# A change to a kernel

A Trainium2 kernel in raw Bass. Each change is traced through the code before it is run; then its result is given, and at the end why.

## The inputs

From the reference program:

~~~python
kernel_name = 'mk_seq_postln_d1_jaxref_r8_a51fd0'
~~~

The reference program's inputs, by name, type and shape:

~~~text
L0_attn_x: float32 [4, 1024, 128]
L0_attn_w_aq: float32 [128, 8, 128]
L0_attn_w_ak: float32 [128, 8, 128]
L0_attn_w_av: float32 [128, 8, 128]
L0_attn_w_ao: float32 [8, 128, 128]
L0_ffn_w1_w: float32 [512, 128]
L0_ffn_w1_s: float32 [512]
L0_ffn_w2_w: float32 [512, 128]
L0_ffn_w2_s: float32 [512]
L0_ffn_h1_w: float32 [512, 512]
L0_ffn_h1_s: float32 [512]
L0_ffn_h2_w: float32 [512, 512]
L0_ffn_h2_s: float32 [512]
L0_ffn_w3_w: float32 [128, 512]
L0_ffn_w3_s: float32 [128]
~~~

## The kernel

This version passes the check below. Parts that the changes do not touch are left out, as marked.

~~~python
from contextlib import ExitStack
import concourse.bass as bass
import numpy as np
from concourse import mybir
F32 = mybir.dt.float32
F32R = mybir.dt.float32r
BF16 = mybir.dt.bfloat16
I32 = mybir.dt.int32
ACT = mybir.ActivationFunctionType
ALU = mybir.AluOpType
AX = mybir.AxisListType
B, T, M = 4, 1024, 128
H, D = 8, 128
HID = 512
P = 128
BANK = 512
HEADS = B * H
PAIRS_OF = H // 2
PAIRS = HEADS // 2
NI = T // P
CHUNKS = T // BANK
TOKENS = B * T
BLOCKS = TOKENS // P
HT = HID // P
EPS = 1e-5
FFN_AT = (0, HID, 2 * HID, (2 + HT) * HID, (2 + 2 * HT) * HID)
FFN_COLS = FFN_AT[4] + HT * M
# ... lines 28 to 31 left out
QK_STEP = (0, 0, 2, 2)
# ... lines 33 to 35 left out
V_STEP = (4, 5, 6, 6)
PV0_PIECES = {6: range(0, 2), 7: range(2, 4)}
PV1_PIECES = {1: range(0, 2), 2: range(2, 4), 3: range(4, 8)}
# ... lines 39 to 41 left out
FILLS_OF = [1 if i < 4 else 2 for i in range(NI)]
FIRST_FILL = [sum(FILLS_OF[:i]) for i in range(NI)]
NT = sum(FILLS_OF)
NQK, NV = len(QK_STEP), len(V_STEP)
PV_BANK = 7
def plan_banks():
    uses = {}
    last = dict.fromkeys(range(PV_BANK), 0)
    for off in range(2):
        for s in range(NI):
            ib, tile_off = (s + 2) % NI, off + (s + 2) // NI
            first = 2 * (ib % 2)
            lent = [bank for bank, free in ((1, LEND1), (3, LEND3)) if s in free]
            after = ([("t", off, FIRST_FILL[s] + k) for k in range(FILLS_OF[s])]
                     + [("qk", off + 1, j) for j in range(NQK) if QK_STEP[j] == s]
                     + [("v", 0, c) for c in range(NV) if V_STEP[c] == NI * off + s])
            for use in [("s", tile_off, ib)] + after:
                if use[0] == "s":
                    uses[use] = [first, first + 1] if ib >= 4 else [first]
                else:
                    uses[use] = [min([4, 5, 6] + lent, key=lambda b: last[b])]
                for bank in uses[use]:
                    last[bank] = len(uses)
    return uses
# ... lines 66 to 72 stand in the diff
    with ctx:
        def sem(name):
            return ctx.enter_context(nc.semaphore(name))
        rT = ctx.enter_context(nc.sbuf_tensor("rT", [P, TOKENS], F32))
        ident = ctx.enter_context(nc.sbuf_tensor("ident", [P, P], F32))
# ... lines 78 to 88 stand in the diff
    rope = sb("rope", [P, 2, T])
    ident_r = sb("ident_r", [P, P], F32R)
    mask_r = sb("mask_r", [P, P], F32R)
    w_stage = sb("w_stage", [P, 2, 4, P], F32R)
# ... lines 93 to 114 stand in the diff
    psum = ctx.enter_context(nc.psum_tensor("psum", [P, 8 * BANK], F32))
    score_ps = psum[:, :4 * BANK].rearrange("p (s h c) -> p s h c", s=2, h=2)
    pv_ps = psum[:, PV_BANK * BANK:]
    taken = {b for j in range(NQK) for b in USES["qk", 2, j]}
# ... lines 119 to 131 stand in the diff
    inv_ready = (sem("inv_ready"), NI)
    probs_ready = (sem("probs_ready"), NI)
    t_filled = (sem("t_filled"), NT)
    t_high = (sem("t_high"), NT)
    t_low = (sem("t_low"), NT)
    qk_projected = (sem("qk_projected"), NQK)
    cos_done = (sem("cos_done"), 4)
    sin_done = (sem("sin_done"), 4)
    rope_done = (sem("rope_done"), 4)
    rope_high = (sem("rope_high"), 4)
    rope_low = (sem("rope_low"), 4)
    v_projected = (sem("v_projected"), NV)
    v_high = (sem("v_high"), NV)
    v_low = (sem("v_low"), NV)
    pv_done = (sem("pv_done"), CHUNKS)
    pv_added = (sem("pv_added"), CHUNKS)
# ... lines 148 to 160 stand in the diff
        return head[0], head[1] + by
    def parity(head):
        return head[1] % 2
    def exists(head):
        n = number(head)
        return not isinstance(n, int) or 0 <= n < HEADS
    def wait_for(eng, signal, head, nth):
        semaphore, each = signal
        if exists(head):
            eng.wait_ge(semaphore, each * number(head) + nth + 1)
    def wait_for_pair(eng, signal, pair, nth):
        if not isinstance(pair, int) or pair >= 0:
            eng.wait_ge(signal[0], signal[1] * pair + nth + 1)
    def wait_for_swap(eng, head, tile):
        if exists(head):
            eng.wait_ge(swap_done[tile % 2][0], 64 * number(head) + 32 * (tile // 2 + 1))
    def earlier(head, nth, by, each):
        return step_on(head, (nth - by) // each), (nth - by) % each
    def run_pairs(eng, body):
        for s in range(NI):
            body((-1, 1), s, 0)
        for b in range(B):
            steps(b, 0, body)
            with eng.Fori(1, PAIRS_OF - (b == B - 1)) as hp:
                steps(b, hp, body)
        steps(B - 1, PAIRS_OF - 1, body)
        for s in range(NI):
            body((PAIRS, 0), s, B)
    def steps(b, hp, body):
        for off in range(2):
            for s in range(NI):
                body((PAIRS_OF * b + hp, off), s, b)
    def rope_tasks(head, s, steps):
        found = []
        for j in range(NQK):
            later, at = divmod(steps[j], NI)
            if at == s and exists(step_on(head, 1 - later)):
                found.append((step_on(head, 1 - later), j))
        return found
    def v_tasks(head, s):
        return [c for c in range(NV) if V_STEP[c] == NI * head[1] + s and exists(head)]
    def is_first(head):
# ... lines 203 to 208 stand in the diff
        return psum[:, USES[use][0] * BANK:(USES[use][0] + 1) * BANK]
    def wait_for_banks(pe, pair, *use):
        for b in USES[use]:
            at, back = ORDER.index(use), pair
            while True:
                at -= 1
                if at < 0:
                    at, back = len(ORDER) - 1, back - 1
                if isinstance(back, int) and back < -1:
                    break
                kind, off, nth = ORDER[at]
                if b not in USES[ORDER[at]] or not (pair_exists(back) if kind == "v" else exists((back, off))):
                    continue
                if kind == "v":
                    wait_for_pair(pe, v_low, back, nth)
                else:
                    signal = {"t": t_low, "qk": cos_done, "s": exp_done}[kind]
                    wait_for(pe, signal, (back, off), nth)
                break
    def split_products(out_ap, left, right, first, last):
        terms = ((0, 0), (0, 1), (1, 0))
        for i, (a, b) in enumerate(terms):
            ins = nc.tensor.matmul(out_ap, left[a], right[b], start=first and i == 0, stop=last and i == 2)
        return ins
# ... lines 233 to 248 stand in the diff
                first = isinstance(pair, int) and pair == 0
                def stage_for_values():
                    src = v_parts[:, :, :2 * P].bitcast(F32) if first else v_split[hp] if not dynamic else \
                        v_split[bass.ds(sp.snap(hp + 0), 1)].rearrange("o p k d -> p (o k) d")
                    wait_for_pair(sp, v_projected, pair - 1, NV - 1)
                    if first:
                        sp.wait_ge(vo_low, 1)
                    sp.dma_start(wv_stage[:].bitcast(F32), src).then_inc(wv_staged, 16)
                for q in range(2):
                    head = (pair, q)
                    src = qk_split[bass.ds(sp.snap(2 * hp + q), 1)].rearrange("o p k d -> p (o k) d") if dynamic else \
                        qk_split[2 * hp + q]
                    if not first:
                        wait_for(sp, qk_projected, step_on(head, -2), NQK - 1)
                        sp.dma_start(w_stage[:, q].bitcast(F32), src).then_inc(w_staged[q][0], 16)
                    if q == 0 and not first:
                        stage_for_values()
# ... lines 266 to 286 stand in the diff
        def _(pe):
            def scores(head, ib):
                wait_for(pe, rope_low, head, 1 if ib < 4 else 3)
                pair, off = head if ("s", head[1], ib) in USES else (head[0] - 1, head[1] + 2)
                wait_for_banks(pe, pair, "s", off, ib)
                q, k = ([qk[:, parity(head), which, part] for part in range(2)] for which in range(2))
                halves, half = score_halves(ib)
                for h in range(halves):
# ... lines 295 to 298 left out
                    if h == halves - 1:
                        nc.tensor.matmul(dst[:, half - P:], ident_r[:], mask_r[:], start=False, stop=False)
# ... lines 301 to 303 left out
            def transpose_probs(head, ib):
                wait_for(pe, probs_ready, head, ib)
                for f in range(FILLS_OF[ib]):
                    nth = FIRST_FILL[ib] + f
                    wait_for_banks(pe, head[0], "t", head[1], nth)
                    for jb in range(4 * f, min(4 * f + 4, ib + 1)):
                        last = nc.tensor.transpose(bank("t", head[1], nth)[:, (jb % 4) * P:(jb % 4 + 1) * P],
                                                   probs[:, ib % 4, jb * P:(jb + 1) * P], ident[:])
                    last.then_inc(t_filled[0], 1)
            def project_qk(running, nth):
# ... lines 314 to 320 stand in the diff
                batch_parity = number(head) // H % 2
                if isinstance(batch_parity, int):
                    x = x_moving[:, batch_parity].rearrange("p a t -> p (a t)")
                    x = [x[:, part * T + c * BANK:part * T + (c + 1) * BANK] for part in range(2)]
                else:
                    x = x_moving[:].rearrange("p b a t -> p (b a t)")
                    x = [x[:, bass.ds(batch_parity * (2 * T) + (part * T + c * BANK), BANK)] for part in range(2)]
                split_products(bank("qk", head[1], nth), (w[:, QH + 2 * which], w[:, QL + 2 * which]), x,
                               True, True).then_inc(qk_projected[0], 1)
            def project_v(pair, b, nth):
# ... lines 331 to 333 left out
                for i in range(2):
                    t0 = (2 * nth + i) * P
                    last = split_products(bank("v", 0, nth)[:, i * 2 * P:(i + 1) * 2 * P],
                                          [x_moving[:, b % 2, part, t0:t0 + P] for part in range(2)],
                                          (wv_stage[:, 0], wv_stage[:, 1]), True, True)
                last.then_inc(v_projected[0], 1)
            def attend(head, chunk, key_blocks):
                if key_blocks[0] == 0:
                    wait_for(pe, t_low, head, NT - 1 if chunk else 3)
                    pair = head[0] + head[1] // 2
                    wait_for_pair(pe, v_low, pair, NV - 1 if chunk else 1)
                    wait_for(pe, pv_added, *earlier(head, chunk, 1, CHUNKS))
                for jb in key_blocks:
                    i0 = max(0, jb * P - chunk * BANK)
                    last = split_products(pv_ps[:, i0:], [vals[:, part, jb, parity(head)] for part in range(2)],
                                          [pT[chunk][:, part, jb, i0:] for part in range(2)],
                                          jb == 0, jb == 4 * chunk + 3)
                if key_blocks[-1] == 4 * chunk + 3:
                    last.then_inc(pv_done[0], 1)
            def step(head, s, b):
                ahead = step_on(head, (s + 2) // NI)
                if before_first(head) and s == 1:
                    pe.wait_ge(vo_loaded, 32)
                    for h in range(H):
                        last = nc.tensor.matmul(vo_ps[:, h * P:(h + 1) * P], raw_w[:, 2, h * P:(h + 1) * P],
                                                raw_w[:, 3, h * P:(h + 1) * P], start=True, stop=True)
                    last.then_inc(vo_ready, 1)
                if before_first(head) and s == NI - 2:
                    pe.wait_ge(masks_ready, 1)
# ... lines 363 to 408 stand in the diff
                old_head, old = earlier(head, ib, 4, NI)
                wait_for(act, t_filled, old_head, FIRST_FILL[old] + FILLS_OF[old] - 1)
                width = (ib + 1) * P
                halves, half = score_halves(ib)
                nc.scalar.activation(probs[:, ib % 4, :width].rearrange("p (h c) -> p h c", h=halves),
                                     score_ps[:, ib % 2, :halves, :half], ACT.Exp,
                                     bias=neg_max[:, n:n + 1], accum_out=row_sum[:, n:n + 1]).then_inc(exp_done[0], 1)
            def transposed_high(head, ib):
                chunk = ib // 4
                if ib % 4 == 0:
                    wait_for(act, pv_done, step_on(head, -1), chunk)
                for f in range(FILLS_OF[ib]):
# ... lines 421 to 423 left out
                    nc.scalar.activation(
                        pT[chunk][:, 0, 4 * f:4 * f + n_blocks, (ib % 4) * P:(ib % 4 + 1) * P],
                        bank("t", head[1], nth)[:, :n_blocks * P].rearrange("p (j i) -> p j i", i=P),
                        ACT.Copy).then_inc(t_high[0], 1)
            def roped_high(head, j):
                which, c = ROPE_TILES[j]
                wait_for(act, rope_done, head, j)
                if j == 0:
                    wait_for(act, scores_ready, step_on(head, -2), NI - 1)
                nc.scalar.activation(qk[:, parity(head), which, 0, c * BANK:(c + 1) * BANK], swapped[:, j],
                                     ACT.Copy).then_inc(rope_high[0], 1)
            def values_high(pair, nth):
                wait_for_pair(act, v_projected, pair, nth)
                if nth == 0:
                    wait_for(act, pv_done, (pair, -1), 1)
                nc.scalar.activation(vals[:, 0, 2 * nth:2 * nth + 2].rearrange("p j q m -> p (j q m)"),
                                     bank("v", 0, nth), ACT.Copy).then_inc(v_high[0], 1)
# ... lines 441 to 460 stand in the diff
                if exists(ahead):
                    exponentiate(ahead, (s + 1) % NI)
                for target, j in rope_tasks(head, s, HIGH_STEP):
                    roped_high(target, j)
                if exists(head):
                    transposed_high(head, s)
                for c in v_tasks(head, s):
                    values_high(head[0], c)
            run_pairs(act, step)
        @block.vector
# ... lines 471 to 483 stand in the diff
                                               parts[:, :, QH].bitcast(F32), ALU.mult, ALU.subtract)
                dve.wait_ge(qk_high, 2 * nth + 2)
                nc.vector.tensor_tensor(parts[:, :, KL], raw_k, parts[:, :, KH].bitcast(F32),
                                        ALU.subtract).then_inc(qk_low, 1)
                if nth == 0:
# ... lines 489 to 495 stand in the diff
                halves, half = score_halves(ib)
                nc.vector.tensor_reduce(neg_max[:, n:n + 1], score_ps[:, ib % 2, :halves, :half], AX.XY, ALU.max,
                                        negate=True).then_inc(max_ready[0], 1)
            def inverse_sum(head, ib):
                n = parity(head) * NI + ib
                wait_for(dve, exp_done, head, ib)
                nc.vector.reciprocal(inv_sum[:, n:n + 1], row_sum[:, n:n + 1]).then_inc(inv_ready[0], 1)
            def transposed_low(head, ib):
                chunk = ib // 4
                for f in range(FILLS_OF[ib]):
                    nth = FIRST_FILL[ib] + f
                    n_blocks = min(4, ib + 1 - 4 * f)
                    high, low = (pT[chunk][:, part, 4 * f:4 * f + n_blocks, (ib % 4) * P:(ib % 4 + 1) * P]
                                 for part in range(2))
                    wait_for(dve, t_high, head, nth)
                    nc.vector.tensor_tensor(
                        low, bank("t", head[1], nth)[:, :n_blocks * P].rearrange("p (j i) -> p j i", i=P),
                        high.bitcast(F32), ALU.subtract).then_inc(t_low[0], 1)
# ... lines 514 to 524 stand in the diff
            def values_low(pair, nth):
                high, low = (vals[:, part, 2 * nth:2 * nth + 2].rearrange("p j q m -> p (j q m)") for part in range(2))
                wait_for_pair(dve, v_high, pair, nth)
                nc.vector.tensor_tensor(low, bank("v", 0, nth), high.bitcast(F32),
                                        ALU.subtract).then_inc(v_low[0], 1)
            def add_head(head, chunk):
                if not exists(head):
                    return
                col = number(head) // H * T + chunk * BANK
                acc = rT[:, bass.ds(col, BANK)] if not isinstance(col, int) else rT[:, col:col + BANK]
                if is_first(head):
                    dve.wait_ge(r_zero, 1)
                wait_for(dve, pv_done, head, chunk)
# ... lines 538 to 552 stand in the diff
                    negative_max(step_on(head, (s + 2) // NI), (s + 2) % NI)
                if s == ADD0_STEP:
                    add_head(step_on(head, -1), 0)
                if s == ADD1_STEP:
                    add_head(step_on(head, -1), 1)
                if exists(head):
                    transposed_low(head, s)
                for target, j in rope_tasks(head, s, QK_STEP):
                    rope_products(target, j)
                for c in v_tasks(head, s):
                    values_low(head[0], c)
            run_pairs(dve, step)
        @block.gpsimd
# ... lines 566 to 572 stand in the diff
                pool.sem_inc(pool_passed, 1)
                p = probs[:, ib % 4, :(ib + 1) * P]
                nc.gpsimd.tensor_scalar(p, p, inv_sum[:, n:n + 1], 1.0, ALU.mult, ALU.mult).then_inc(probs_ready[0], 1)
            def rope_sum(head, j):
                wait_for_swap(pool, head, j)
                wait_for(pool, cos_done, head, j)
                nc.gpsimd.tensor_tensor(swapped[:, j], by_cos[:, j], swapped[:, j], ALU.add).then_inc(rope_done[0], 1)
            def roped_low(head, j):
                which, c = ROPE_TILES[j]
                high, low = (qk[:, parity(head), which, part, c * BANK:(c + 1) * BANK] for part in range(2))
                wait_for(pool, rope_high, head, j)
                nc.gpsimd.tensor_tensor(low, swapped[:, j], high.bitcast(F32), ALU.subtract).then_inc(rope_low[0], 1)
            def step(head, s, b):
                ahead = step_on(head, (s + 1) // NI)
                if exists(ahead):
                    normalize(ahead, (s + 1) % NI)
# ... lines 589 to 593 left out
def feed_forward(nc, ctx, sem, rT, ident, raw, ffn_loaded, x_tok, scales_in, out):
    def sb(name, shape, dt=F32):
        return ctx.enter_context(nc.sbuf_tensor(name, shape, dt))
    TWO = TOKENS // (2 * BANK)
    PER = BANK // P
    F1, F2, G1, G2, F3 = FFN_AT
# ... lines 600 to 603 left out
    w = sb("w", [P, 2, FFN_COLS], F32R)
    scales = sb("scales", [P, 4 * HT + 1])
    y = sb("y", [P, BLOCKS, M])
    r_stage = sb("r_stage", [P, 2, BANK])
    y_norm = sb("y_norm", [P, 2, PER, M])
    yT = sb("yT", [P, 2, 2, BANK], F32R)
    hid = sb("hid", [P, 2, 2, 2, HT, BANK], F32R)
    gate = sb("gate", [P, 2, BANK])
    value = sb("value", [P, 4, BANK])
    outT = sb("outT", [P, 2, BANK])
    norms = []
    for i in range(2):
        norms.append({name: sb(f"{name}{i}", [P, 2 * PER] + more) for name, more in (
            ("stats", [6]), ("mean_var", [2]), ("var", []), ("work", []), ("rstd", []), ("shift", []))})
    ps = ctx.enter_context(nc.psum_tensor("ps", [P, 2, HT, BANK], F32))
# ... lines 619 to 621 left out
        (sem(n), 2) for n in ("r_staged", "r_turned", "r_added", "y_ready", "y_kept", "y_turned", "yT_high", "yT_low"))
# ... lines 623 to 626 left out
        (sem(n), 2) for n in ("out_filled", "out_copied", "out_turned", "y_summed"))
    links = [(sem("norm1_link"), LINKS), (sem("norm2_link"), LINKS)]
    out_ready, stored, norm_passed = (sem("out_ready"), 1), sem("stored"), sem("norm_passed")
    def exists(two):
        return not isinstance(two, int) or 0 <= two < TWO
    def wait_for(eng, signal, two, nth):
        if exists(two):
            eng.wait_ge(signal[0], signal[1] * two + nth + 1)
    def run_all(body):
        def run(eng):
            body(-1)
            body(0)
            with eng.Fori(1, TWO - 1) as two:
# ... lines 640 to 645 left out
    def w_at(base, part, k, o):
        return w[:, part, base + k + o:base + k + o + P]
    def chunk_of(tensor, two, c):
        if isinstance(two, int):
            return tensor[:, (2 * two + c) * BANK:(2 * two + c + 1) * BANK]
        return tensor[:, bass.ds((2 * two + c) * BANK, BANK)]
    y_flat = y[:].rearrange("p b m -> p (b m)")
    terms = ((0, 0), (0, 1), (1, 0))
    with nc.Block() as block:
        @block.sync
        def _(sp):
            sp.dma_start(y[:, :2 * PER], x_tok[:, :2 * PER]).then_inc(first_loaded, 16)
            sp.dma_start(scales[:], scales_in).then_inc(scales_loaded, 16)
            sp.dma_start(y[:, 2 * PER:], x_tok[:, 2 * PER:]).then_inc(rest_loaded, 16)
            def body(two):
                if exists(two - 1 if isinstance(two, int) else 0):
                    wait_for(sp, out_ready, two - 1, 0)
                    if isinstance(two, int):
                        rows = slice((two - 1) * 2 * PER, two * 2 * PER)
                    else:
                        rows = bass.ds((two - 1) * (2 * PER), 2 * PER)
                    sp.dma_start(out[:, rows], y[:, rows]).then_inc(stored, 16)
            run_all(body)(sp)
            sp.wait_ge(stored, 16 * TWO)
        @block.tensor
        def _(pe):
            def turn_r(two, c):
                if isinstance(two, int) and two == 0:
                    src = rT[:, c * BANK:(c + 1) * BANK]
                else:
                    wait_for(pe, r_staged, two, c)
                    src = r_stage[:, c]
                for i in range(PER):
                    last = nc.tensor.transpose(ps[:, 0, c, i * P:(i + 1) * P], src[:, i * P:(i + 1) * P], ident[:])
                last.then_inc(r_turned[0], 1)
            def turn_y(two, c):
                wait_for(pe, y_ready, two, c)
                for i in range(PER):
                    last = nc.tensor.transpose(ps[:, 0, c, i * P:(i + 1) * P], y_norm[:, c, i], ident[:])
                last.then_inc(y_turned[0], 1)
            def gated_layer(two):
                for o in range(HT):
                    for c in range(2):
# ... lines 689 to 694 left out
                        for n, base in enumerate((F1, F2)):
                            for i, (a, b) in enumerate(terms):
                                last = nc.tensor.matmul(gate_ps(o, c, n), w_at(base, a, 0, o * P), yT[:, c, b],
                                                        start=i == 0, stop=i == 2)
                        last.then_inc(gated[0], 1)
            def hidden_layer(two, layer, c, middle):
                base = (G1, G2)[layer]
                for k in range(HT):
                    wait_for(pe, hid_low, two, (2 * HT * layer + 2 * k + c) if layer == 0 else (2 + c) * HT + k)
                    if k == 0 and layer == 0:
                        if isinstance(two, int) and two == 0:
                            pe.wait_ge(w_low, 2)
                    if k == 0 and layer == 1:
# ... lines 708 to 710 left out
                        if isinstance(two, int) and two == 0:
# ... lines 712 to 714 left out
                    for o in (2, 3, 0, 1) if k == 0 and layer == 0 else range(HT):
                        if k == 0 and layer == 0 and o in (0, 2):
                            wait_for(pe, value_done, two, 2 * (HT - (1 if o == 0 else 2)) + c)
                        for i, (a, b) in enumerate(terms):
                            last = nc.tensor.matmul(ps[:, c, o], w_at(base, a, k * HID, o * P), hid[:, c, layer, b, k],
# ... lines 720 to 722 left out
            def last_layer(two, c):
                if c == 0:
                    wait_for(pe, yT_low, two + 1, 1)
                if isinstance(two, int) and two == 0:
                    pe.wait_ge(w_low, 4)
                for k in range(HT):
                    wait_for(pe, hid_low, two, (4 + c) * HT + k)
                    for i, (a, b) in enumerate(terms):
# ... lines 731 to 733 left out
            def turn_out(two, c):
                wait_for(pe, out_copied, two, c)
                for i in range(PER):
                    last = nc.tensor.transpose(ps[:, c, 1, i * P:(i + 1) * P], outT[:, c, i * P:(i + 1) * P], ident[:])
                last.then_inc(out_turned[0], 1)
            def ahead(two, turn, layer):
                if exists(two + 1 if isinstance(two, int) else 0):
                    for c in range(2):
                        if exists(two):
# ... lines 743 to 746 left out
            def body(two):
                if exists(two):
                    if isinstance(two, int) and two == 0:
# ... lines 750 to 764 left out
        def _(act):
            def body(two):
                def split_y():
                    if exists(two + 1 if isinstance(two, int) else 0):
                        for c in range(2):
                            wait_for(act, y_turned, two + 1, c)
                            nc.scalar.activation(yT[:, c, 0], ps[:, 0, c], ACT.Copy).then_inc(yT_high[0], 1)
                if not exists(two):
                    if two < 0:
                        act.wait_ge(ffn_loaded, 80)
                        for a, b in ((F1, G1), (G1, G2), (G2, F3), (F3, FFN_COLS)):
                            nc.scalar.activation(w[:, 0, a:b], raw[:, a:b], ACT.Copy).then_inc(w_high, 1)
# ... lines 777 to 779 left out
                def gated_high(nth):
# ... lines 781 to 784 left out
                    nc.scalar.activation(hid[:, c, 0, 0, o], value[:, nth % 4], ACT.Copy).then_inc(hid_high[0], 1)
# ... lines 786 to 794 left out
                for layer, at in enumerate((SG1, SG2)):
# ... lines 796 to 804 left out
                for c in range(2):
                    wait_for(act, out_filled, two, c)
                    nc.scalar.activation(outT[:, c], ps[:, c, 0], ACT.Copy,
# ... lines 808 to 810 left out
        def _(pool):
            def body(two):
                nxt = two + 1
                if isinstance(two, int) and two < 0:
                    pool.sem_inc(r_staged[0], 2)
                elif exists(nxt if isinstance(nxt, int) else 0):
                    for c in range(2):
                        wait_for(pool, r_turned, two, c)
                        nc.gpsimd.tensor_copy(r_stage[:, c], chunk_of(rT, nxt, c)).then_inc(r_staged[0], 1)
                if isinstance(two, int) and two < 0:
                    for i, (a, b) in enumerate(((F1, G1), (G1, G2), (G2, F3), (F3, FFN_COLS))):
                        pool.wait_ge(w_high, i + 1)
                        nc.gpsimd.tensor_tensor(w[:, 1, a:b], raw[:, a:b], w[:, 0, a:b].bitcast(F32),
                                                ALU.subtract).then_inc(w_low, 1)
                if exists(nxt if isinstance(nxt, int) else 0):
# ... lines 826 to 831 left out
        def _(dve):
            def block_of(two, i):
                if isinstance(two, int):
                    return y[:, two * 2 * PER + i]
                return y[:, bass.ds(two * (2 * PER) + i, 1)].rearrange("p o m -> p (o m)")
            def norm_factors(which, two):
                t = norms[which]
                count = [0]
                def link(ins):
                    ins.then_inc(links[which][0], 1)
# ... lines 842 to 846 left out
                dve.sem_inc(norm_passed, 1)
# ... lines 848 to 861 left out
            def first_norm(two):
                if not exists(two if isinstance(two, int) else 0):
                    return
                t = norms[0]
                for c in range(2):
                    wait_for(dve, r_turned, two, c)
                    part = chunk_of(y_flat, two, c)
                    nc.vector.tensor_tensor(part, ps[:, 0, c], part, ALU.add).then_inc(r_added[0], 1)
# ... lines 870 to 878 left out
            def split_y(two):
                if exists(two if isinstance(two, int) else 0):
                    for c in range(2):
                        wait_for(dve, yT_high, two, c)
                        nc.vector.tensor_tensor(yT[:, c, 1], ps[:, 0, c], yT[:, c, 0].bitcast(F32),
                                                ALU.subtract).then_inc(yT_low[0], 1)
            def second_norm(two):
                if not exists(two if isinstance(two, int) else 0):
# ... lines 887 to 890 left out
                for i in range(2 * PER):
                    part = block_of(two, i)
                    last = nc.vector.tensor_scalar(part, part, t["rstd"][:, i:i + 1], t["shift"][:, i:i + 1],
                                                   ALU.mult, ALU.add)
                last.then_inc(out_ready[0], 1)
            def low(two, c, layer_parity, o, nth):
                wait_for(dve, hid_high, two, nth)
                nc.vector.tensor_tensor(hid[:, c, layer_parity, 1, o], value[:, nth % 4],
                                        hid[:, c, layer_parity, 0, o].bitcast(F32), ALU.subtract).then_inc(hid_low[0], 1)
            def body(two):
                if not exists(two):
# ... lines 902 to 932 left out
                for c in range(2):
                    wait_for(dve, out_turned, two, c)
                    wait_for(dve, y_kept, two, c)
                    part = chunk_of(y_flat, two, c)
                    nc.vector.tensor_tensor(part, ps[:, c, 1], part, ALU.add).then_inc(y_summed[0], 1)
            run_all(body)(dve)
def kernel(**inputs):
# ... lines 940 to 947 left out
    angle = (np.arange(T, dtype=np.float32)[None, :] * freq[:, None]).astype(np.float32).astype(np.float64)
    cos, sin = np.cos(angle), np.sin(angle)
    rope = np.stack([np.concatenate([cos, cos]), np.concatenate([sin, -sin])], axis=1).astype(np.float32)
    def by_tile(a, tiles):
        return a.T.reshape(tiles, P, -1).transpose(1, 0, 2).reshape(P, -1)
    x = take("attn_x").reshape(TOKENS, M)
    scales = np.concatenate([take(n).reshape(-1, P).T for n in
                             ("ffn_w1_s", "ffn_w2_s", "ffn_h1_s", "ffn_h2_s", "ffn_w3_s")], axis=1)
    arrays = {
        "xT": c(x.T),
        "x_tok": c(x.reshape(BLOCKS, P, M).transpose(1, 0, 2)),
        "w_q": c(take("attn_w_aq").reshape(M, H * D)),
        "w_k": c(take("attn_w_ak").reshape(M, H * D)),
        "w_vT": c(take("attn_w_av").transpose(2, 1, 0).reshape(D, H * M)),
        "w_o": c(take("attn_w_ao").transpose(1, 0, 2).reshape(D, H * M)),
        "rope_in": rope,
        "ident_in": np.eye(P, dtype=np.float32),
        "mask_in": np.triu(np.full((P, P), MASKED, np.float32), 1),
# ... lines 966 to 973 left out
    args = [nc.dram_tensor(n, a.shape, mybir.dt.from_np(a.dtype), kind="ExternalInput").ap() for n, a in arrays.items()]
    out = nc.dram_tensor("out", (P, BLOCKS, M), F32, kind="ExternalOutput").ap()
    build(nc, *args, out)
    r = run_bass_kernel_spmd(nc, [arrays], core_ids=[0])
    return r.results[0]["out"].transpose(1, 0, 2).reshape(B, T, M)
~~~

## The check

Each version is built for the chip and then run in the instruction-level simulator with its race detector on. The run must end, and the outputs must be finite and agree with the reference within bounds. A version can fail by a data race, a semaphore race, a deadlock, NaN or inf, wrong values, a read of memory that it has not written, or a refusal by the build. The simulator fills memory that was never written with NaN and refuses most reads of bytes that still belong to an earlier tile.

## Change 1, to the kernel above

~~~diff
--- before.py
+++ after.py
@@ -66,7 +66,6 @@
 USES = plan_banks()
 ORDER = list(USES)
 def build(nc, xT, x_tok, w_q, w_k, w_vT, w_o, rope, ident_in, mask_in, f1, f2, g1, g2, f3, scales, out):
-    x_split = nc.dram_tensor("x_split", (B - 2, P, 2, T), F32, kind="Internal").ap()
     qk_split = nc.dram_tensor("qk_split", (H, P, 4, P), F32, kind="Internal").ap()
     v_split = nc.dram_tensor("v_split", (H // 2, P, 2, 2 * P), F32, kind="Internal").ap()
     ctx = ExitStack()
@@ -78,11 +77,11 @@
         ffn_raw = ctx.enter_context(nc.sbuf_tensor("ffn_raw", [P, FFN_COLS], F32))
         ffn_loaded = sem("ffn_loaded")
         attn = ctx.enter_context(ExitStack())
-        attention(nc, attn, sem, rT, ident, x_split, qk_split, v_split, xT, w_q, w_k, w_vT, w_o, rope, ident_in, mask_in,
+        attention(nc, attn, sem, rT, ident, qk_split, v_split, xT, w_q, w_k, w_vT, w_o, rope, ident_in, mask_in,
                   ffn_raw, (f1, f2, g1, g2, f3), ffn_loaded)
         attn.close()
         feed_forward(nc, ctx, sem, rT, ident, ffn_raw, ffn_loaded, x_tok, scales, out)
-def attention(nc, ctx, sem, rT, ident, x_split, qk_split, v_split, xT, w_q, w_k, w_vT, w_o, rope_in, ident_in, mask_in,
+def attention(nc, ctx, sem, rT, ident, qk_split, v_split, xT, w_q, w_k, w_vT, w_o, rope_in, ident_in, mask_in,
               ffn_raw, ffn_weights, ffn_loaded):
     def sb(name, shape, dt=F32, where=ctx):
         return where.enter_context(nc.sbuf_tensor(name, shape, dt))
@@ -93,22 +92,22 @@
     wv_stage = sb("wv_stage", [P, 2, 2 * P], F32R)
     x_moving = sb("x_moving", [P, 2, 2, T], F32R)
     qk = sb("qk", [P, 2, 2, 2, T], F32R)
-    by_sin = sb("by_sin", [P, 2, BANK])
+    by_sin = sb("by_sin", [P, NQK, BANK])
     by_cos = sb("by_cos", [P, NQK, BANK])
     swapped = sb("swapped", [P, NQK, BANK])
     pre = ExitStack()
-    raw_x = sb("raw_x", [P, B, T], F32, pre)
+    raw_first = sb("raw_first", [P, T], F32, pre)
     raw_w = sb("raw_w", [P, 4, H * P], F32, pre)
     qk_parts = sb("qk_parts", [P, H - 2, 4, P], F32R, pre)
     v_parts = sb("v_parts", [P, 2, H * P], F32R, pre)
     mask_f = sb("mask_f", [P, P], F32, pre)
     warm = sb("warm", [P, 1], F32, pre)
     pre.close()
-    x_parts = ffn_raw[:, :(B - 2) * 2 * T].bitcast(F32R).rearrange("p (b a t) -> p b a t", b=B - 2, a=2)
+    raw_x = [raw_first[:]] + [ffn_raw[:, b * T:(b + 1) * T] for b in range(B - 1)]
+    pT1 = sb("pT1", [P, 2, 8, BANK], F32R)
+    vals = sb("vals", [P, 2, NI, 2, P], F32R)
+    pT = [sb("pT0", [P, 2, 4, BANK], F32R), pT1]
     probs = sb("probs", [P, 4, T])
-    pT0 = sb("pT0", [P, 2, 4, BANK], F32R)
-    pT = [pT0, sb("pT1", [P, 2, 8, BANK], F32R)]
-    vals = sb("vals", [P, 2, NI, 2, P], F32R)
     neg_max = sb("neg_max", [P, 2 * NI])
     row_sum = sb("row_sum", [P, 2 * NI])
     inv_sum = sb("inv_sum", [P, 2 * NI])
@@ -119,13 +118,14 @@
     vo_bank = next(b for b in range(PV_BANK) if not taken & {b, b + 1})
     vo_ps = psum[:, vo_bank * BANK:(vo_bank + 2) * BANK]
     weight_parts = ((slice(0, 2), w_stage), (slice(2, H), qk_parts))
-    qk_loaded, vo_loaded, consts_loaded = sem("qk_loaded"), sem("vo_loaded"), sem("consts_loaded")
+    qk_loaded = [sem("qk_loaded0"), sem("qk_loaded1")]
+    vo_loaded, masks_loaded, rope_loaded = sem("vo_loaded"), sem("masks_loaded"), [sem("rope_loaded0"), sem("rope_loaded1")]
     x_loaded = [sem(f"x_loaded{b}") for b in range(B)]
     qk_high, qk_low, x_high, x_low = sem("qk_w_high"), sem("qk_w_low"), sem("x_high"), sem("x_low")
     vo_ready, vo_high, vo_low = sem("vo_ready"), sem("vo_high"), sem("vo_low")
-    w_saved, x_saved, warm_zero = sem("w_saved"), sem("x_saved"), sem("warm_zero")
+    w_saved, warm_zero = sem("w_saved"), sem("warm_zero")
     r_zero, masks_ready = sem("r_zero"), sem("masks_ready")
-    W_SAVED, X_SAVED = 16 * (len(weight_parts) + 2), 16 * (B - 2)
+    W_SAVED = 16 * (len(weight_parts) + 2)
     scores_ready = (sem("scores_ready"), NI)
     max_ready = (sem("max_ready"), NI)
     exp_done = (sem("exp_done"), NI)
@@ -148,13 +148,10 @@
     swap_done = [(sem("swap_done0"), 64), (sem("swap_done1"), 64)]
     w_staged = [(sem("w_staged0"), 16), (sem("w_staged1"), 16)]
     wv_staged = sem("wv_staged")
-    x_moved = sem("x_moved")
     pool_passed = sem("pool_passed")
     def score_halves(ib):
         width = (ib + 1) * P
         return (1, width) if width <= BANK else (2, width // 2)
-    def x_part(b, part):
-        return x_moving[:, b, part] if b < 2 else x_parts[:, b - 2, part]
     def number(head):
         return 2 * head[0] + head[1]
     def step_on(head, by):
@@ -203,6 +200,8 @@
         return isinstance(head[0], int) and number(head) == 0
     def before_first(head):
         return isinstance(head[0], int) and head[0] < 0
+    def odd_of_batch(head, b):
+        return isinstance(head[0], int) and number(head) == H * b + 1 and b < B - 1
     def pair_exists(pair):
         return not isinstance(pair, int) or 0 <= pair < PAIRS
     def bank(*use):
@@ -233,16 +232,27 @@
     with nc.Block() as block:
         @block.sync
         def _(sp):
-            sp.dma_start(raw_w[:, 0], w_q).then_inc(qk_loaded, 16)
-            sp.dma_start(raw_w[:, 1], w_k).then_inc(qk_loaded, 16)
-            sp.dma_start(rope[:], rope_in).then_inc(consts_loaded, 16)
-            sp.dma_start(mask_f[:], mask_in).then_inc(consts_loaded, 16)
-            sp.dma_start(ident[:], ident_in).then_inc(consts_loaded, 16)
-            for b in range(1, B):
-                sp.dma_start(raw_x[:, b], xT[:, b * T:(b + 1) * T]).then_inc(x_loaded[b], 16)
-            def stage_x_moving(b):
-                wait_for_pair(sp, v_projected, PAIRS_OF * (b - 1) - 1, NV - 1)
-                sp.dma_start(x_moving[:, b % 2].bitcast(F32), x_split[b - 2]).then_inc(x_moved, 16)
+            first, rest = slice(0, 2 * P), slice(2 * P, H * P)
+            sp.dma_start(raw_w[:, 0, first], w_q[:, first]).then_inc(qk_loaded[0], 16)
+            sp.dma_start(raw_w[:, 1, first], w_k[:, first]).then_inc(qk_loaded[0], 16)
+            sp.dma_start(rope[:, :, :BANK], rope_in[:, :, :BANK]).then_inc(rope_loaded[0], 16)
+            sp.dma_start(mask_f[:], mask_in).then_inc(masks_loaded, 16)
+            sp.dma_start(ident[:], ident_in).then_inc(masks_loaded, 16)
+            sp.dma_start(rope[:, :, BANK:], rope_in[:, :, BANK:]).then_inc(rope_loaded[1], 16)
+            sp.dma_start(raw_w[:, 2], w_vT).then_inc(vo_loaded, 16)
+            sp.dma_start(raw_w[:, 3], w_o).then_inc(vo_loaded, 16)
+            sp.dma_start(raw_w[:, 0, rest], w_q[:, rest]).then_inc(qk_loaded[1], 16)
+            sp.dma_start(raw_w[:, 1, rest], w_k[:, rest]).then_inc(qk_loaded[1], 16)
+            def save_weights():
+                for nth, (heads, parts) in enumerate(weight_parts):
+                    sp.wait_ge(qk_low, nth + 1)
+                    sp.dma_start(qk_split[heads].rearrange("h p k d -> p h k d"),
+                                 parts[:].bitcast(F32)).then_inc(w_saved, 16)
+                sp.wait_ge(vo_low, 1)
+                for part in range(2):
+                    sp.dma_start(v_split[:, :, part].rearrange("h p d -> p h d"),
+                                 v_parts[:, part].bitcast(F32).rearrange("p (h d) -> p h d", d=2 * P)).then_inc(
+                                     w_saved, 16)
             def stage_pair(b, hp):
                 pair = PAIRS_OF * b + hp
                 dynamic = not isinstance(hp, int)
@@ -266,21 +276,23 @@
                     for j in range(NQK):
                         wait_for(sp, sin_done, head, j)
                         for lo, hi in ((0, 64), (64, 0)):
-                            sp.dma_start(swapped[lo:lo + 64, j], by_sin[hi:hi + 64, j % 2]).then_inc(
+                            sp.dma_start(swapped[lo:lo + 64, j], by_sin[hi:hi + 64, j]).then_inc(
                                 swap_done[j % 2][0], 16)
                     if q == 0 and first:
+                        save_weights()
                         stage_for_values()
             stage_pair(0, 0)
+            for b in range(1, B):
+                sp.dma_start(raw_x[b], xT[:, b * T:(b + 1) * T]).then_inc(x_loaded[b], 16)
             sp.wait_ge(w_saved, W_SAVED)
             with sp.Fori(1, PAIRS_OF) as hp:
                 stage_pair(0, hp)
-            sp.wait_ge(x_saved, X_SAVED)
-            for base, src in zip(FFN_AT, ffn_weights):
-                sp.dma_start(ffn_raw[:, base:base + src.shape[1]], src).then_inc(ffn_loaded, 16)
             for b in range(1, B):
+                if b == B - 1:
+                    sp.wait_ge(x_low, B)
+                    for base, src in zip(FFN_AT, ffn_weights):
+                        sp.dma_start(ffn_raw[:, base:base + src.shape[1]], src).then_inc(ffn_loaded, 16)
                 stage_pair(b, 0)
-                if b < B - 1:
-                    stage_x_moving(b + 1)
                 with sp.Fori(1, PAIRS_OF) as hp:
                     stage_pair(b, hp)
         @block.tensor
@@ -314,7 +326,7 @@
                 head = step_on(running, 1)
                 if nth == 0:
                     pe.wait_ge(w_staged[parity(head)][0], 16 * (head[0] + head[1] // 2) + 16)
-                    pe.wait_ge(x_moved, 16 * (number(head) // H) + 16)
+                    pe.wait_ge(x_low, number(head) // H + 1)
                 wait_for_banks(pe, running[0], "qk", head[1], nth)
                 w = w_stage[:, parity(head)]
                 which, c = ROPE_TILES[nth]
@@ -363,46 +375,35 @@
                     pe.wait_ge(vo_low, 1)
                 if exists(ahead):
                     scores(ahead, (s + 2) % NI)
-                if s in PV0_PIECES and exists(head):
-                    attend(head, 0, PV0_PIECES[s])
-                if s in PV1_PIECES and exists(step_on(head, -1)):
-                    attend(step_on(head, -1), 1, PV1_PIECES[s])
                 if exists(head):
                     transpose_probs(head, s)
                 for target, j in rope_tasks(head, s, QK_STEP):
                     project_qk(step_on(target, -1), j)
                 for c in v_tasks(head, s):
                     project_v(head[0], b, c)
+                if s in PV0_PIECES and exists(head):
+                    attend(head, 0, PV0_PIECES[s])
+                if s in PV1_PIECES and exists(step_on(head, -1)):
+                    attend(step_on(head, -1), 1, PV1_PIECES[s])
             run_pairs(pe, step)
         @block.scalar
         def _(act):
-            act.dma_start(raw_x[:, 0], xT[:, :T]).then_inc(x_loaded[0], 16)
-            act.dma_start(raw_w[:, 2], w_vT).then_inc(vo_loaded, 16)
-            act.dma_start(raw_w[:, 3], w_o).then_inc(vo_loaded, 16)
+            act.dma_start(raw_x[0], xT[:, :T]).then_inc(x_loaded[0], 16)
             act.wait_ge(warm_zero, 1)
             nc.scalar.activation(warm[:], warm[:], ACT.Exp)
             def high_of_x(b):
                 act.wait_ge(x_loaded[b], 16)
-                nc.scalar.activation(x_part(b, 0), raw_x[:, b], ACT.Copy).then_inc(x_high, 1)
-            high_of_x(0)
-            act.wait_ge(qk_loaded, 32)
-            for heads, parts in weight_parts:
+                if b >= 2:
+                    act.wait_ge(v_projected[0], NV * PAIRS_OF * (b - 1))
+                nc.scalar.activation(x_moving[:, b % 2, 0], raw_x[b], ACT.Copy).then_inc(x_high, 1)
+            def high_of_weights(nth):
+                act.wait_ge(qk_loaded[nth], 32)
+                heads, parts = weight_parts[nth]
                 raw_q, raw_k = (raw_w[:, i].rearrange("p (h d) -> p h d", h=H)[:, heads] for i in range(2))
                 nc.scalar.activation(parts[:, :, QH], raw_q, ACT.Copy, scale=SCORE_SCALE).then_inc(qk_high, 1)
                 nc.scalar.activation(parts[:, :, KH], raw_k, ACT.Copy).then_inc(qk_high, 1)
-            def save_x(b):
-                act.wait_ge(x_low, b + 1)
-                act.dma_start(x_split[b - 2], x_parts[:, b - 2].bitcast(F32)).then_inc(x_saved, 16)
-            def save_weights():
-                for nth, (heads, parts) in enumerate(weight_parts):
-                    act.wait_ge(qk_low, nth + 1)
-                    act.dma_start(qk_split[heads].rearrange("h p k d -> p h k d"),
-                                  parts[:].bitcast(F32)).then_inc(w_saved, 16)
-                act.wait_ge(vo_low, 1)
-                for part in range(2):
-                    act.dma_start(v_split[:, :, part].rearrange("h p d -> p h d"),
-                                  v_parts[:, part].bitcast(F32).rearrange("p (h d) -> p h d", d=2 * P)).then_inc(
-                                      w_saved, 16)
+            high_of_x(0)
+            high_of_weights(0)
             def exponentiate(head, ib):
                 n = parity(head) * NI + ib
                 wait_for(act, max_ready, head, ib)
@@ -441,20 +442,15 @@
             def step(head, s, b):
                 ahead = step_on(head, (s + 1) // NI)
                 if before_first(head) and s == 1:
+                    act.wait_ge(masks_loaded, 32)
+                    nc.scalar.activation(ident_r[:], ident[:], ACT.Copy)
+                    nc.scalar.activation(mask_r[:], mask_f[:], ACT.Copy).then_inc(masks_ready, 1)
+                if before_first(head) and s == 4:
                     act.wait_ge(vo_ready, 1)
                     nc.scalar.activation(v_parts[:, 0], vo_ps, ACT.Copy).then_inc(vo_high, 1)
-                if before_first(head) and s == 4:
-                    for b in range(1, B):
-                        high_of_x(b)
-                if before_first(head) and s == NI - 2:
-                    save_weights()
-                if before_first(head) and s == NI - 1:
-                    act.wait_ge(vo_low, 1)
-                    act.wait_ge(x_low, B)
-                    act.wait_ge(masks_ready, 1)
-                if is_first(head) and s == NI - 1:
-                    for b in range(2, B):
-                        save_x(b)
+                    high_of_weights(1)
+                if odd_of_batch(head, b) and s == 5:
+                    high_of_x(b + 1)
                 if is_first(head) and s == 4:
                     act.wait_ge(w_saved, W_SAVED)
                     act.wait_ge(wv_staged, 16)
@@ -471,13 +467,10 @@
         def _(dve):
             def low_of_x(b):
                 dve.wait_ge(x_high, b + 1)
-                ins = nc.vector.tensor_tensor(x_part(b, 1), raw_x[:, b], x_part(b, 0).bitcast(F32), ALU.subtract)
-                ins.then_inc(x_low, 1)
-                if b < 2:
-                    dve.wait_ge(x_low, b + 1)
-                    dve.sem_inc(x_moved, 16)
-            low_of_x(0)
-            for nth, (heads, parts) in enumerate(weight_parts):
+                nc.vector.tensor_tensor(x_moving[:, b % 2, 1], raw_x[b], x_moving[:, b % 2, 0].bitcast(F32),
+                                        ALU.subtract).then_inc(x_low, 1)
+            def low_of_weights(nth):
+                heads, parts = weight_parts[nth]
                 dve.wait_ge(qk_high, 2 * nth + 1)
                 raw_q, raw_k = (raw_w[:, i].rearrange("p (h d) -> p h d", h=H)[:, heads] for i in range(2))
                 nc.vector.scalar_tensor_tensor(parts[:, :, QL], raw_q, SCORE_SCALE,
@@ -489,7 +482,8 @@
                     dve.wait_ge(qk_low, 1)
                     for buffer in range(2):
                         dve.sem_inc(w_staged[buffer][0], 16)
-            dve.wait_ge(consts_loaded, 48)
+            low_of_x(0)
+            low_of_weights(0)
             def negative_max(head, ib):
                 n = parity(head) * NI + ib
                 wait_for(dve, scores_ready, head, ib)
@@ -514,11 +508,12 @@
             def rope_products(head, j):
                 c = ROPE_TILES[j][1]
                 projected = bank("qk", 1 if parity(head) else 2, j)
-                old_head, old = earlier(head, j, 2, 4)
+                if is_first(head):
+                    dve.wait_ge(rope_loaded[c], 16)
                 wait_for(dve, qk_projected, head, j)
-                wait_for_swap(dve, old_head, old)
+                wait_for_swap(dve, step_on(head, -1), j)
                 wait_for(dve, rope_low, step_on(head, -1), j)
-                nc.vector.tensor_tensor(by_sin[:, j % 2], projected, rope[:, 1, c * BANK:(c + 1) * BANK],
+                nc.vector.tensor_tensor(by_sin[:, j], projected, rope[:, 1, c * BANK:(c + 1) * BANK],
                                         ALU.mult).then_inc(sin_done[0], 1)
                 nc.vector.tensor_tensor(by_cos[:, j], projected, rope[:, 0, c * BANK:(c + 1) * BANK],
                                         ALU.mult).then_inc(cos_done[0], 1)
@@ -538,15 +533,13 @@
                 wait_for(dve, pv_added, *earlier(head, chunk, 2, CHUNKS))
                 nc.vector.tensor_tensor(acc, pv_ps[:], acc, ALU.add).then_inc(pv_added[0], 1)
             def step(head, s, b):
-                if before_first(head) and s == 3:
+                if before_first(head) and s == 5:
                     dve.wait_ge(vo_high, 1)
                     nc.vector.tensor_tensor(v_parts[:, 1], vo_ps, v_parts[:, 0].bitcast(F32),
                                             ALU.subtract).then_inc(vo_low, 1)
-                    nc.vector.tensor_copy(ident_r[:], ident[:])
-                    nc.vector.tensor_copy(mask_r[:], mask_f[:]).then_inc(masks_ready, 1)
-                if before_first(head) and s == 5:
-                    for b in range(1, B):
-                        low_of_x(b)
+                    low_of_weights(1)
+                if odd_of_batch(head, b) and s == 5:
+                    low_of_x(b + 1)
                 if exists(step_on(head, (s + 1) // NI)):
                     inverse_sum(step_on(head, (s + 1) // NI), (s + 1) % NI)
                 if exists(step_on(head, (s + 2) // NI)):
@@ -566,7 +559,6 @@
         def _(pool):
             nc.gpsimd.memset(warm[:], 0.0).then_inc(warm_zero, 1)
             nc.gpsimd.memset(rT[:], 0.0).then_inc(r_zero, 1)
-            pool.wait_ge(consts_loaded, 48)
             def normalize(head, ib):
                 n = parity(head) * NI + ib
                 wait_for(pool, inv_ready, head, ib)
~~~

### Trace

1. The diff in order.
 - `x_split` and its parameters go.
 - `by_sin` grows from 2 to `NQK` = 4 slots.
 - `raw_x` becomes `raw_first` plus `ffn_raw` columns 0 to 3071; `x_parts` goes; `pT1` and `vals` now come first, then `pT0`, `probs`.
 - `qk_loaded`, `rope_loaded` are split in two, `masks_loaded` is new, and `x_saved` and `x_moved` go.
 - `odd_of_batch` is added.
 - SP: loads are split, `save_weights` moves here, x loads follow `stage_pair(0, 0)`, FFN loads wait for `x_low` B, and swap DMAs read `by_sin[.., j]`.
 - PE: `project_qk` waits on `x_low`, and `attend` moves behind the transposes and projections.
 - ACT and DVE: x splits for b >= 1 move to head 8(b-1)+1, s=5; weight group 1 moves into the prologue; ACT makes `ident_r` and `mask_r`.
 - DVE `rope_products`: the wait on tile j-2 becomes a wait on tile j of the previous head.
 - Pool: the constants wait goes.

2. Space, in bytes per partition. `rT` 16384, `ident` 512, `ffn_raw` 5632*4 = 22528, `rope` 8192, `ident_r` and `mask_r` 1024, `w_stage` 4096, `wv_stage` 2048, `x_moving` 16384, `qk` 32768, `by_sin`, `by_cos` and `swapped` 8192 each: 128512. `pT1` 32768, `vals` 16384, `pT0` 16384 and `probs` 16384 bring 210432; three statistics tensors add 192, giving 210624. The usable space is about 208 KiB, so the printed tensors fit.

3. Does a new tensor overwrite live preparation data? Relative offsets: `raw_first` 0-4096, `raw_w` to 20480, `qk_parts` to 32768, `v_parts` to 40960, `mask_f` to 41472, `warm` after it. `pT1` is 0-32768, `vals` 32768-49152, and `pT0` starts at 49152, clear of all of these. `pT1` and `vals` are first written at head 0, s=4, after `act.wait_ge(w_saved, W_SAVED)` and `act.wait_ge(wv_staged, 16)`. These cover the DMA reads of `qk_parts` and `v_parts`. The DVE reads of `raw_w` precede `qk_low`. `mask_f` and `warm` lie in `vals` part 1, which DVE writes after `v_high`, behind ACT's own reads. Closed.

4. x buffers. Batch 1 is split at head 1, s=5; x[1] was loaded after `stage_pair(0, 0)`, whose last wait is `sin_done` of head 1, produced during head 0. Batch 2 goes into `x_moving[:, 0]` at head 9 after `v_projected` >= 4*4*1 = 16, hence after batch 0's last use. Batch 3 goes into slot 1 at head 17 after 32. `project_qk` for heads 0, 8, 16 and 24 waits for `x_low` 1, 2, 3 and 4. The pairs 0, 4 and 8 are static in `steps(b, 0, body)`, so `odd_of_batch` is true once each. FFN loads wait for `x_low` 4, which follows both reads of `raw_x[3]`. These reuses are ordered.

5. Prologue order. ACT makes the masks at s=1, `vo_high` and weight group 1 at s=4; DVE follows at s=5; PE waits for `masks_ready` and `vo_low` at s=6 before scores may touch the `vo_ps` banks. SP saves after head 0's four swaps, which need only tile products from s=0 and s=2. No cycle appears. `rope_loaded[c]` is awaited for head 0, since target (-1, 2) has number 0.

6. Moved `attend`. Chunk 0 still ends at s=7, chunk 1 at s=3; the next `transposed_high` waits come at the next head's s=0 and s=4. The value of `ADD1_STEP` is left out; even at 3, the transpose of step 3 needs `probs_ready`, which Pool raises after `inv_ready` from DVE's step 2, and earlier `t_low` counts, so no cycle is shown.

7. Does the new `by_sin` protocol keep the data safe? Tile j of the next head rewrites slot j after `wait_for_swap(dve, step_on(head, -1), j)`, so the slot itself has been read. The destination `swapped[:, j]` is guarded by `rope_low` of the previous head. The bytes are protected in that direction.

8. Does the semaphore still identify the tile? `swap_done[0]` receives tiles 0 and 2, two DMAs each with +16; tile 0 is awaited at `64*n + 32`, tile 2 at `64*n + 64`. Before the change, the product of tile 2 waited through `earlier(head, j, 2, 4)` for tile 0's swap. SP's `wait_for(sp, sin_done, head, 2)` therefore implied that both DMAs of tile 0 had landed. That wait is removed.

9. Head 0 by hand. DVE at prologue s=0 makes tiles 0 and 1. SP sees `sin_done` >= 1 and issues two DMAs on `swap_done[0]`, then two on `swap_done[1]`. At s=2 DVE makes tile 2 after `qk_projected` >= 3; the previous head does not exist, so its swap and `rope_low` waits vanish. SP sees `sin_done` >= 3 and issues two more DMAs on `swap_done[0]`. Pool's wait for tile 0 is `swap_done[0] >= 32`, while up to 64 may arrive from four DMAs in flight.

10. Does another chain close this? On PE between s=0 and s=2 stand the vo matmuls and `wait_for_banks`, which for an earlier qk tile waits for `cos_done`, a DVE signal that needs no swap. DVE's `inverse_sum` first exists at s=7 and `transposed_low` at head 0, so ACT's `rope_done` wait cannot reach DVE by s=2. In later heads `HIGH_STEP` (left out) may supply a chain through `exp_done` or `t_high`; for head 0 it cannot. Queue order on SP does not help either: the Trainium skill's DMA page says completion is not FIFO per issuing engine, and that two DMAs in flight on one semaphore can satisfy a wait before the earlier one has landed. Thus 32 can be met by one tile 0 DMA plus one tile 2 DMA, or by a mix of engine increments. The tile 1 and 3 pair on `swap_done[1]` has the same shape. `rope_sum` could then read `swapped[:, 0]` half written.

11. Weighing. The riskiest memory reuses, `pT1` over `raw_w` and x in `ffn_raw`, close by `w_saved` and `x_low`. The open fault is the shared swap semaphore: a wait that different increments can meet, present in head 0 whatever the left-out step tables hold. The unordered read of `swapped` is its consequence, so a semaphore race is the first expected report; a data race is the alternative label.

Verdict before the run: it fails with a semaphore race (chance of passing: 17 in 100).

### Result

The version failed with a semaphore race.

~~~text
SemaphoreRace: SP (I-69) increments semaphore 141:swap_done0 from 32 to 48 and is not ordered after Pool (I-9031)'s wait for it >= 32, which can be met by SP (I-63) (incremented it to 16), SP (I-64) (incremented it to 32) and also by SP (I-64) (incremented it to 32) and this update: on hardware the wait may pass after either.
~~~

## Trying a fix

Steps 8 to 10 name this fault. I-63 and I-64, raising `swap_done0` to 16 and 32, are the tile 0 swaps; the update from 32 to 48 is SP I-69, tile 2's first DMA; Pool I-9031 waits for 32. One semaphore per tile separates them and keeps the dropped `j - 2` wait dropped; tiles 1 and 3 are mended too.

~~~diff
--- before.py
+++ after.py
@@ -146,5 +146,5 @@
     pv_done = (sem("pv_done"), CHUNKS)
     pv_added = (sem("pv_added"), CHUNKS)
-    swap_done = [(sem("swap_done0"), 64), (sem("swap_done1"), 64)]
+    swap_done = [(sem(f"swap_done{j}"), 32) for j in range(NQK)]
     w_staged = [(sem("w_staged0"), 16), (sem("w_staged1"), 16)]
     wv_staged = sem("wv_staged")
@@ -171,5 +171,5 @@
     def wait_for_swap(eng, head, tile):
         if exists(head):
-            eng.wait_ge(swap_done[tile % 2][0], 64 * number(head) + 32 * (tile // 2 + 1))
+            eng.wait_ge(swap_done[tile][0], 32 * number(head) + 32)
     def earlier(head, nth, by, each):
         return step_on(head, (nth - by) // each), (nth - by) % each
@@ -278,5 +278,5 @@
                         for lo, hi in ((0, 64), (64, 0)):
                             sp.dma_start(swapped[lo:lo + 64, j], by_sin[hi:hi + 64, j]).then_inc(
-                                swap_done[j % 2][0], 16)
+                                swap_done[j][0], 16)
                     if q == 0 and first:
                         save_weights()
~~~

Each semaphore now receives 32 per head, and both waits ask for `32 * number(head) + 32`. Tile j's next increments need `sin_done`, which DVE raises only after waiting for the previous head's full count on that semaphore, so they follow the counted ones. Two semaphores are added, with no new wait and no SBUF, so a deadlock or a lack of space is unlikely. The main risk is a second race in the moved preparation work that this one hid. Chance of passing: 85 in 100.

The patched version passed the check.

The run confirms that one semaphore per tile closes the reported race, with no further failure reported; the patched version was not run on a chip. It cures the fault and keeps the four `by_sin` slots without the old wait on tile j-2, at the price of two more semaphores. The three edits belong together, so none is proven alone. They already cover tiles 1 and 3; the printed code shows no other place to mend.

## Why change 1 failed

An increment that a wait did not count is safe when it is ordered after the wait, or after the increments that the wait counted; here tile 2's was ordered after neither. The Trainium skill's DMA page gives the reason: completion is not FIFO per issuing engine, and two DMAs in flight on one semaphore can satisfy a wait early. Before the change, `earlier(head, j, 2, 4)` supplied the second kind of order. A chip could be harmed too: `rope_sum` could read `swapped[:, 0]` before one of its halves landed (not run).

The trace in hindsight. The verdict before the run was right. Steps 8 to 10 decided it: the removed wait on tile j-2, head 0's threshold of 32, and the search for another chain before tile 2.

Step 6 rests on the left-out `ADD1_STEP`, and step 10 leaves later heads to the left-out `HIGH_STEP`.

The patched version keeps the moved `attend`, the buffer layout and the x splits, and its pass settles the doubt of step 6 for the simulator only. Because it changes the swap semaphores, it does not show whether later heads raced too.

To carry over. When a buffer gets more slots and its reuse wait is relaxed, check whether that wait also kept DMAs sharing one semaphore from being in flight together while a wait counts the increments of only some of them, especially for the first head, where waits on a previous head vanish.
